# A change to a kernel

A Trainium2 kernel in Tile for eight cores. Each change is traced through the code before it is run; then its result is given, and at the end why.

## The reference

~~~python
import numpy as np
import jax
import jax.numpy as jnp
def _softmax(x, axis=-1):
    return jax.nn.softmax(x, axis=axis)
def _gelu(x):
    return jax.nn.gelu(x, approximate=True)
def _silu(x):
    return jax.nn.silu(x)
def _sigmoid(x):
    return jax.nn.sigmoid(x)
def _layernorm(x, axis=-1, eps=1e-05):
    m = jnp.mean(x, axis=axis, keepdims=True)
    v = jnp.var(x, axis=axis, keepdims=True)
    return (x - m) / jnp.sqrt(v + eps)
def _scatter_add(tgt, idx, src, axis=0):
    return tgt.at[idx].add(src)
def _segment_sum(src, seg, n):
    return jax.ops.segment_sum(src, seg, n)
kernel_name = 'mk_hybrid_d1_jaxref_r4_43a904'
def setup_float32(seed: int=0):
    np.random.seed(seed)
    _w = jnp.asarray
    def _L0_attn_a_setup():
        import jax, jax.numpy as jnp
        import numpy as np
        HIDDEN = 512
        NUM_HEADS = 16
        HEAD_DIM = HIDDEN // NUM_HEADS
        key = jax.random.key(0)
        ks = jax.random.split(key, 5)
        B, S, H = (2, 512, HIDDEN)
        qkv_bound = float(np.sqrt(6.0 / (H + 3 * H)))
        out_bound = float(np.sqrt(6.0 / (H + H)))
        return {'x': jax.random.normal(ks[0], (B, S, H), dtype=jnp.float32), 'W_qkv': jax.random.uniform(ks[1], (3 * H, H), minval=-qkv_bound, maxval=qkv_bound, dtype=jnp.float32), 'b_qkv': jnp.zeros((3 * H,), dtype=jnp.float32), 'W_out': jax.random.uniform(ks[2], (H, H), minval=-out_bound, maxval=out_bound, dtype=jnp.float32), 'b_out': jnp.zeros((H,), dtype=jnp.float32)}
    _L0_attn_a_in = _L0_attn_a_setup()
    def _L0_attn_b_setup():
        import jax, jax.numpy as jnp
        import numpy as np
        B, T, C = (4, 512, 512)
        NUM_HEADS = 16
        HEAD_SIZE = C // NUM_HEADS
        key = jax.random.key(0)
        ks = jax.random.split(key, 5)
        scale = 0.02
        return {'x': jax.random.normal(ks[0], (B, T, C), dtype=jnp.float32), 'w_qkv': jax.random.normal(ks[1], (C, 3 * NUM_HEADS * HEAD_SIZE), dtype=jnp.float32) * scale, 'b_qkv': jax.random.normal(ks[2], (3 * NUM_HEADS * HEAD_SIZE,), dtype=jnp.float32) * scale, 'w_proj': jax.random.normal(ks[3], (NUM_HEADS * HEAD_SIZE, C), dtype=jnp.float32) * scale, 'b_proj': jax.random.normal(ks[4], (C,), dtype=jnp.float32) * scale}
    _L0_attn_b_in = _L0_attn_b_setup()
    def _L0_ffn_setup():
        import jax, jax.numpy as jnp
        import numpy as np
        DIM_IN = 512
        DIM_HIDDEN = 2048
        key = jax.random.key(0)
        k_x, k_g, k_u, k_d = jax.random.split(key, 4)
        s_in = 1.0 / np.sqrt(DIM_IN)
        s_hid = 1.0 / np.sqrt(DIM_HIDDEN)
        x = jax.random.normal(k_x, (4, 512, DIM_IN), dtype=jnp.float32)
        w_gate = jax.random.uniform(k_g, (DIM_HIDDEN, DIM_IN), jnp.float32, -s_in, s_in)
        w_up = jax.random.uniform(k_u, (DIM_HIDDEN, DIM_IN), jnp.float32, -s_in, s_in)
        w_down = jax.random.uniform(k_d, (DIM_IN, DIM_HIDDEN), jnp.float32, -s_hid, s_hid)
        return {'x': x, 'w_gate': w_gate, 'w_up': w_up, 'w_down': w_down}
    _L0_ffn_in = _L0_ffn_setup()
    _d = {'L0_attn_a_x': _L0_attn_a_in['x'], 'L0_attn_a_W_qkv': _L0_attn_a_in['W_qkv'], 'L0_attn_a_b_qkv': _L0_attn_a_in['b_qkv'], 'L0_attn_a_W_out': _L0_attn_a_in['W_out'], 'L0_attn_a_b_out': _L0_attn_a_in['b_out'], 'L0_attn_b_w_qkv': _L0_attn_b_in['w_qkv'], 'L0_attn_b_b_qkv': _L0_attn_b_in['b_qkv'], 'L0_attn_b_w_proj': _L0_attn_b_in['w_proj'], 'L0_attn_b_b_proj': _L0_attn_b_in['b_proj'], 'L0_ffn_w_gate': _L0_ffn_in['w_gate'], 'L0_ffn_w_up': _L0_ffn_in['w_up'], 'L0_ffn_w_down': _L0_ffn_in['w_down']}
    _x0 = _d['L0_attn_a_x']
    _d['L0_attn_a_x'] = jax.random.normal(jax.random.fold_in(jax.random.key(0), 1), (2, 1024, 512), dtype=_x0.dtype)
    del _x0
    return _d
def reference_float32(L0_attn_a_x, L0_attn_a_W_qkv, L0_attn_a_b_qkv, L0_attn_a_W_out, L0_attn_a_b_out, L0_attn_b_w_qkv, L0_attn_b_b_qkv, L0_attn_b_w_proj, L0_attn_b_b_proj, L0_ffn_w_gate, L0_ffn_w_up, L0_ffn_w_down):
    def _L0_attn_a_ref(x, W_qkv, b_qkv, W_out, b_out):
        import jax, jax.numpy as jnp
        import numpy as np
        HIDDEN = 512
        NUM_HEADS = 16
        HEAD_DIM = HIDDEN // NUM_HEADS
        B, S, H = x.shape
        qkv = x @ W_qkv.T + b_qkv
        q, k, v = jnp.split(qkv, 3, axis=-1)
        def to_heads(t):
            return t.reshape(B, S, NUM_HEADS, HEAD_DIM).transpose(0, 2, 1, 3)
        q, k, v = (to_heads(q), to_heads(k), to_heads(v))
        scale = HEAD_DIM ** (-0.5)
        scores = jnp.einsum('bnqd,bnkd->bnqk', q, k) * scale
        causal = jnp.triu(jnp.ones((S, S), dtype=bool), k=1)
        scores = jnp.where(causal, -jnp.inf, scores)
        attn = jax.nn.softmax(scores, axis=-1)
        out = jnp.einsum('bnqk,bnkd->bnqd', attn, v)
        out = out.transpose(0, 2, 1, 3).reshape(B, S, H)
        return out @ W_out.T + b_out
    def _L0_attn_b_ref(x, w_qkv, b_qkv, w_proj, b_proj):
        import jax, jax.numpy as jnp
        import numpy as np
        B, T, C = (4, 512, 512)
        NUM_HEADS = 16
        HEAD_SIZE = C // NUM_HEADS
        b, t, c = x.shape
        h, d = (NUM_HEADS, HEAD_SIZE)
        qkv = x @ w_qkv + b_qkv
        q, k, v = jnp.split(qkv, 3, axis=-1)
        q = q.reshape(b, t, h, d).transpose(0, 2, 1, 3)
        k = k.reshape(b, t, h, d).transpose(0, 2, 1, 3)
        v = v.reshape(b, t, h, d).transpose(0, 2, 1, 3)
        scores = jnp.einsum('bhqd,bhkd->bhqk', q, k) * d ** (-0.5)
        causal = jnp.tril(jnp.ones((t, t), dtype=bool))
        scores = jnp.where(causal, scores, jnp.float32(-jnp.inf))
        attn = jax.nn.softmax(scores, axis=-1)
        out = jnp.einsum('bhqk,bhkd->bhqd', attn, v)
        out = out.transpose(0, 2, 1, 3).reshape(b, t, h * d)
        return out @ w_proj + b_proj
    def _L0_ffn_ref(x, w_gate, w_up, w_down):
        import jax, jax.numpy as jnp
        import numpy as np
        DIM_IN = 512
        DIM_HIDDEN = 2048
        gate = jnp.einsum('bsd,hd->bsh', x, w_gate)
        up = jnp.einsum('bsd,hd->bsh', x, w_up)
        gated = jax.nn.silu(gate) * up
        return jnp.einsum('bsh,dh->bsd', gated, w_down)
    x = L0_attn_a_x
    x = x + _L0_attn_a_ref(_layernorm(x, axis=-1), L0_attn_a_W_qkv, L0_attn_a_b_qkv, L0_attn_a_W_out, L0_attn_a_b_out)
    x = x + _L0_ffn_ref(_layernorm(x, axis=-1), L0_ffn_w_gate, L0_ffn_w_up, L0_ffn_w_down)
    x = x + _L0_attn_b_ref(_layernorm(x, axis=-1), L0_attn_b_w_qkv, L0_attn_b_b_qkv, L0_attn_b_w_proj, L0_attn_b_b_proj)
    x = x + _L0_ffn_ref(_layernorm(x, axis=-1), L0_ffn_w_gate, L0_ffn_w_up, L0_ffn_w_down)
    return x
_drawn_inputs = setup_float32
def setup_float32(seed=0):
    import zlib
    import numpy as np
    out = dict(_drawn_inputs(seed))
    spreads = {'L0_attn_a_b_qkv': (0.0, 0.1), 'L0_attn_a_b_out': (0.0, 0.1)}
    factors = {'L0_attn_b_b_qkv': 6.516, 'L0_attn_b_b_proj': 2.991}
    for name, (base, spread) in spreads.items():
        noise = np.random.default_rng([zlib.crc32(name.encode()), seed]).standard_normal(out[name].shape)
        drawn = base * np.exp(spread * noise) if base else spread * noise
        out[name] = jnp.asarray(drawn.astype(out[name].dtype))
    for name, factor in factors.items():
        out[name] = (out[name] * factor).astype(out[name].dtype)
    return out
def setup_inputs():
    return {k: jnp.asarray(v).astype(jnp.bfloat16) for k, v in setup_float32(0).items()}
def reference(**inputs):
    out = reference_float32(**{k: v.astype(jnp.float32) for k, v in inputs.items()})
    return jax.tree.map(lambda v: v.astype(jnp.bfloat16), out)
~~~

## The kernel

This version passes the check below.

~~~python
from concourse import mybir
import concourse.bass as bass
F32 = mybir.dt.float32
BF = mybir.dt.bfloat16
I16 = mybir.dt.int16
AF = mybir.ActivationFunctionType
ALU = mybir.AluOpType
GROUPS = [list(range(8))]
SCALE = 32 ** -0.5
def input_shard_spec():
    return {"L0_attn_a_x": ("core_a", None, None)}
def kernel(tc, ins, outs):
    nc = tc.nc
    out = outs[0]
    x = ins["L0_attn_a_x"]
    PS = bass.MemoryType.PSUM
    pid = nc.partition_id()
    seq = pid // 4
    chunk = pid % 4
    import contextlib
    es = contextlib.ExitStack()
    with es:
        con = es.enter_context(tc.tile_pool(name="con", bufs=1))
        dram = es.enter_context(tc.tile_pool(name="dram", bufs=1, space=bass.MemoryType.DRAM))
        wk = es.enter_context(tc.tile_pool(name="wk", bufs=3))
        mmp = es.enter_context(tc.tile_pool(name="mmp", bufs=3, space=PS))
        sp = es.enter_context(tc.tile_pool(name="sp", bufs=2, space=PS))
        op_ = es.enter_context(tc.tile_pool(name="op", bufs=2, space=PS))
        yp = es.enter_context(tc.tile_pool(name="yp", bufs=1, space=PS))
        ident = con.tile([128, 128], BF, name="ident")
        nc.gpsimd.memset(ident[:], 0.0)
        nc.gpsimd.affine_select(out=ident[:], in_=ident[:], pattern=[[-1, 128]], base=0, channel_multiplier=1,
                                compare_op=ALU.not_equal, fill=1.0)
        half = con.tile([128, 1], F32, name="half")
        nc.gpsimd.memset(half[:], -0.5)
        wide = con.tile([128, 4, 32], F32, name="wide")
        nc.gpsimd.memset(wide[:], -1.0)
        nc.gpsimd.affine_select(out=wide[:], in_=wide[:], pattern=[[32, 4], [1, 32]], base=0, channel_multiplier=-1,
                                compare_op=ALU.is_ge, fill=0.0)
        QB = [con.tile([128, 4, 4, 128], BF, name=f"qb{t}") for t in range(2)]
        NPD = 3
        PD = [[con.tile([128, 4, 128], BF, name=f"pd{n}{b}") for b in range(4)] for n in range(NPD)]
        nc.gpsimd.memset(QB[0][:], 0.0)
        for n in range(NPD):
            for b in range(1, 4):
                nc.gpsimd.memset(PD[n][b][:, :, 0:32 * b], 0.0)
        xs = [con.tile([128, 4, 512], BF, name=f"xs{h}") for h in range(2)]
        for n in range(4):
            (nc.scalar if n % 2 else nc.sync).dma_start(out=xs[0][:, n, :], in_=x[0, 128 * n:128 * n + 128, :])
        ba, bb = ins["L0_attn_a_b_qkv"], ins["L0_attn_b_b_qkv"]
        def bias_pp(src, n, name, eng):
            t = con.tile([128, n], BF, name=name + "b")
            eng.dma_start(out=t[:], in_=src.rearrange("(g p) -> p g", p=128))
            return t, con.tile([128, n], F32, name=name)
        def bias_bc(src, name, eng):
            t = con.tile([128, 512], BF, name=name)
            eng.dma_start(out=t[:], in_=src.rearrange("(o n) -> o n", o=1).broadcast_to([128, 512]))
            return t
        bqk_, bv, bo, wout = {}, {}, {}, {}
        bqk_["a"] = bias_pp(ba[0:1024], 8, "bqka", nc.scalar)
        bv["a"] = bias_bc(ba[1024:1536], "bva", nc.scalar)
        wqa = [con.tile([128, 4, 512], BF, name=f"wqa{i}") for i in range(3)]
        W = ins["L0_attn_a_W_qkv"]
        xob = con.tile([128, 2, 512], BF, name="xob")
        xv = x[0].rearrange("(t b c r) d -> c b r t d", t=2, b=4, c=4)
        nc.sync.dma_start_transpose(out=wqa[1][:], in_=W[512:1024, :])
        nc.sync.dma_start_transpose(out=wqa[0][:], in_=W[0:512, :])
        nc.sync.dma_start(out=xs[1][:], in_=x[0, 512:1024, :].rearrange("(n p) d -> p n d", p=128))
        nc.sync.dma_start_transpose(out=wqa[2][:], in_=W[1024:1536, :])
        for b in range(4):
            nc.scalar.dma_start(out=xob[32 * b:32 * b + 32, :, :], in_=xv[bass.ds(chunk, 1), b].rearrange("c r t d -> (c r) t d"))
        wout["a"] = con.tile([128, 4, 512], BF, name="wouta")
        wout["b"] = con.tile([128, 4, 512], BF, name="woutb")
        nc.sync.dma_start_transpose(out=wout["a"][:], in_=ins["L0_attn_a_W_out"][:, :])
        bo["a"] = bias_bc(ins["L0_attn_a_b_out"][:], "boa", nc.sync)
        bqk_["b"] = bias_pp(bb[0:1024], 8, "bqkb", nc.sync)
        bv["b"] = bias_bc(bb[1024:1536], "bvb", nc.sync)
        bo["b"] = bias_bc(ins["L0_attn_b_b_proj"][:], "bob", nc.sync)
        bqk = {l: v[1] for l, v in bqk_.items()}
        wg = con.tile([128, 4, 2048], BF, name="wg")
        wu = con.tile([128, 4, 2048], BF, name="wu")
        wd = con.tile([128, 16, 512], BF, name="wd")
        nc.sync.dma_start_transpose(out=wg[:], in_=ins["L0_ffn_w_gate"][:, :])
        nc.sync.dma_start_transpose(out=wu[:], in_=ins["L0_ffn_w_up"][:, :])
        nc.sync.dma_start_transpose(out=wd[:], in_=ins["L0_ffn_w_down"][:, :])
        wqb = con.tile([128, 4, 1536], BF, name="wqb")
        nc.sync.dma_start(out=wqb[:], in_=ins["L0_attn_b_w_qkv"].rearrange("(k p) n -> p k n", p=128))
        nc.sync.dma_start(out=wout["b"][:], in_=ins["L0_attn_b_w_proj"].rearrange("(k p) n -> p k n", p=128))
        now = [8000.0]
        def run(gen):
            for _ in gen:
                pass
        def sched(gens):
            ready = [0.0] * len(gens)
            conds = [None] * len(gens)
            live = list(range(len(gens)))
            while live:
                can = [i for i in live if conds[i] is None or conds[i]()]
                go = [i for i in can if ready[i] <= now[0]]
                if not go:
                    now[0] = min(ready[i] for i in can)
                    continue
                i = go[0]
                conds[i] = None
                step = next(gens[i], None)
                if step is None:
                    live.remove(i)
                elif callable(step):
                    conds[i] = step
                elif isinstance(step, tuple):
                    now[0] += step[0]
                    ready[i] = now[0] + step[1]
                else:
                    ready[i] = step
        events = {}
        def when(*names):
            yield lambda: all(n in events for n in names)
            yield max(events[n] for n in names)
        def fire(name, delay=0):
            events[name] = now[0] + delay
            return
            yield
        def layernorm(src, xT, box=None):
            st = wk.tile([128, 6], F32, name="st")
            mv = wk.tile([128, 2], F32, name="mv")
            ve = wk.tile([128, 1], F32, name="ve")
            rs = wk.tile([128, 1], F32, name="rs")
            xn = wk.tile([128, 512], BF, name="xnl", bufs=2)
            nc.vector.bn_stats(st[:], src)
            nc.vector.bn_aggr(mv[:], st[:])
            nc.vector.tensor_scalar(ve[:], mv[:, 1:2], 1e-5, None, op0=ALU.add)
            pw = nc.gpsimd.tensor_tensor(rs[:], ve[:], half[:], op=ALU.pow)
            if box is not None:
                box.append(pw)
            yield 0, 1600
            nc.vector.tensor_scalar(xn[:], src, mv[:, 0:1], rs[:], op0=ALU.subtract, op1=ALU.mult)
            yield 0, 600
            transpose4(xn[:], xT[:], nc.vector)
            yield 264, 600
        def after(cc, ins):
            for sig in cc.barrier_signals:
                tc.add_manual_dep(sig, ins.ins.name, mybir.DependencyInfo(
                    mybir.DependencyClass.NoSync, mybir.DependencyReason.DATA), reason="signal order")
        def transpose4(src, dst, eng):
            pt = mmp.tile([128, 4, 128], BF, name="pt", tag="mm")
            for k in range(4):
                nc.tensor.transpose(pt[:, k, :], src[:, 128 * k:128 * k + 128], ident[:])
            if eng is nc.scalar:
                nc.scalar.copy(dst, pt[:])
            else:
                nc.vector.tensor_copy(dst, pt[:])
        pdn = [0]
        def make_q(l, t, wq, xnT):
            ps = mmp.tile([128, 4, 128], F32, name="psq", tag="mm")
            for g in range(4):
                for k in range(4):
                    nc.tensor.matmul(ps[:, g, :], lhsT=wq(k, g), rhs=xnT(k), start=k == 0, stop=k == 3)
                yield 264, 0
            q = wk.tile([128, 4, 128], BF, name="q", bufs=2)
            nc.vector.tensor_tensor(q[:], ps[:], bqk[l][:, 0:4].unsqueeze(2).to_broadcast([128, 4, 128]), op=ALU.add)
            for j in range(4):
                sl = slice(32 * j, 32 * j + 32)
                nc.vector.tensor_copy(QB[t][sl, :, j, :], q[sl, :, :])
        def nosync(inst, earlier, why):
            tc.add_manual_dep(inst.ins, earlier.ins.name, mybir.DependencyInfo(
                mybir.DependencyClass.NoSync, mybir.DependencyReason.DATA), reason=why)
        def attention(l, t, KT, V, kbs, O, part=None, keep=None, slack=0):
            units = [(g, kb) for g in range(4) for kb in kbs]
            obs, Ps = {}, {}
            opener = [None]
            def scores(u):
                g, kb = u
                b = kb - 4 * t
                s = sp.tile([128, 4, 128], F32, name="s")
                if b < 0:
                    P = wk.tile([128, 4, 128], BF, name="pf", bufs=6)
                    nc.tensor.matmul(s[:], lhsT=KT(g, kb), rhs=QB[t][:, g, :, :], start=True, stop=True)
                    nc.scalar.activation(P[:], s[:], AF.Exp, scale=SCALE)
                else:
                    if b == 0:
                        pdn[0] += 1
                    P = PD[pdn[0] % NPD][b]
                    nc.tensor.matmul(s[:, :, 32 * b:], lhsT=KT(g, kb), rhs=QB[t][:, g, :, 32 * b:], start=True, stop=True)
                    nc.scalar.activation(P[:, :, 32 * b:], s[:, :, 32 * b:], AF.Exp, scale=SCALE)
                    pm = P[:, :, 32 * b:32 * b + 32]
                    nc.vector.tensor_tensor(pm.bitcast(I16), pm.bitcast(I16), mask[:], op=ALU.bitwise_and)
                Ps[u] = P
                return 512 - 128 * max(b, 0)
            def values(u):
                g, kb = u
                gp = g // 2
                if g % 2 == 0 and kb == kbs[0]:
                    obs[gp] = op_.tile([128, 8, 33], F32, name="ob", tag="acc")
                ob, P = obs[gp], Ps.pop(u)
                for j in range(4):
                    h = 4 * g + j
                    first = h % 8 == 0 and kb == kbs[0]
                    mm = nc.tensor.matmul(ob[:, h % 8, :], lhsT=P[:, j, :], rhs=V(kb, h), start=first,
                                          stop=h % 8 == 7 and kb == kbs[-1], skip_group_check=True)
                    if first:
                        opener[0] = mm
                    elif kb == kbs[0]:
                        nosync(mm, opener[0], "bank opener")
                if g % 2 == 0 or kb != kbs[-1]:
                    return
                if keep is not None:
                    nc.vector.tensor_copy(keep[gp][:], ob[:])
                    return
                acc = ob
                if part is not None:
                    acc = part[gp]
                    nc.vector.tensor_tensor(acc[:], acc[:], ob[:], op=ALU.add)
                rc = wk.tile([128, 8], F32, name="rc")
                nc.vector.reciprocal(rc[:], acc[:, :, 32])
                nc.vector.tensor_tensor(O[:, 8 * gp:8 * gp + 8, :], acc[:, :, 0:32],
                                        rc[:].unsqueeze(2).to_broadcast([128, 8, 32]), op=ALU.mult)
            LAG = 4
            for i in range(len(units) + LAG):
                pe = act = 0
                if i < len(units):
                    n = scores(units[i])
                    pe, act = n / 1.95, (n + 61) / 1.2
                else:
                    act = 400
                if i >= LAG:
                    values(units[i - LAG])
                    pe += 100
                yield pe, max(act, 330) - pe + slack
        def proj(l, O, res, dst):
            oT = wk.tile([128, 4, 128], BF, name="oT", bufs=2)
            yield 0, 600
            transpose4(O[:].rearrange("p h d -> p (h d)"), oT[:], nc.vector)
            yield 264, 600
            ps = mmp.tile([128, 512], F32, name="psy", tag="mm")
            for k in range(4):
                nc.tensor.matmul(ps[:], lhsT=oT[:, k, :], rhs=wout[l][:, k, :], start=k == 0, stop=k == 3)
            nc.vector.tensor_tensor(dst, ps[:], res, op=ALU.add)
            yield 1050, 800
        def ffn(xT, x1, dst, lag=2, start=0, dstart=0, before=None, name=None):
            y = None
            pend = []
            yield start
            def down():
                nonlocal y
                p, hh = pend.pop(0)
                if p == 0:
                    y = yp.tile([128, 512], F32, name="y")
                for i in range(2):
                    nc.tensor.matmul(y[:], lhsT=hh[:, i, :], rhs=wd[:, 2 * p + i, :], start=p + i == 0, stop=p == 7 and i == 1)
                    yield 262, 0
            for p in range(8):
                gu = mmp.tile([128, 4, 128], F32, name="gu", tag="mm")
                for w, wt in enumerate((wg, wu)):
                    for i in range(2):
                        for k in range(4):
                            nc.tensor.matmul(gu[:, 2 * w + i, :], lhsT=wt[:, k, 256 * p + 128 * i:256 * p + 128 * i + 128],
                                             rhs=xT[:, k, :], start=k == 0, stop=k == 3)
                        if (w, i) != (1, 1):
                            yield 264, 0
                th = wk.tile([128, 2, 128], F32, name="th")
                nc.scalar.activation(th[:], gu[:, 0:2, :], AF.Tanh, scale=0.5)
                sg = wk.tile([128, 2, 128], F32, name="sg")
                nc.vector.scalar_tensor_tensor(sg[:], th[:], 1.0, gu[:, 0:2, :], op0=ALU.add, op1=ALU.mult)
                hh = wk.tile([128, 2, 128], BF, name="hh", bufs=8)
                nc.vector.tensor_tensor(hh[:], sg[:], gu[:, 2:4, :], op=ALU.mult)
                yield 264, 0
                pend.append((p, hh))
                if len(pend) > lag:
                    if pend[0][0] == 0:
                        yield dstart
                        if before is not None:
                            yield from when(before)
                    yield from down()
            while pend:
                if len(pend) == 1:
                    yield 0, 700
                yield from down()
            nc.vector.scalar_tensor_tensor(dst, y[:], 0.5, x1, op0=ALU.mult, op1=ALU.add)
            if name is not None:
                yield from fire(name)
            yield 0, 800
        def newT(n):
            return con.tile([128, 4, 128], BF, name=f"xT{n}")
        xnT = [con.tile([128, 4, 512], BF, name=f"xnT{h}") for h in range(2)]
        KTa = [con.tile([128, 4, 512], BF, name=f"kta{h}") for h in range(2)]
        Va = [con.tile([128, 4, 528], BF, name=f"va{t}") for t in range(2)]
        X = [con.tile([128, 512], F32, name=f"xres{t}") for t in range(2)]
        RB = [con.tile([128, 512], F32, name=f"rb{t}") for t in range(2)]
        def prep_r(t):
            rb = nc.gpsimd.tensor_tensor(RB[t][:], xob[:, t, :], bo["a"][:], op=ALU.add)
            nosync(rb, norm[1].pw, "after the norm")
        class Norm:
            def __init__(self, t):
                self.t = t
                self.ve = wk.tile([128, 4], F32, name="ve4", bufs=2)
                self.mv = [wk.tile([128, 2], F32, name="mv4", bufs=8) for n in range(4)]
                self.rs = wk.tile([128, 4], F32, name="rs4", bufs=2)
            def stats(self, n):
                st = wk.tile([128, 6], F32, name="st")
                ve, mv = self.ve, self.mv
                nc.vector.bn_stats(st[:], xs[self.t][:, n, :])
                nc.vector.bn_aggr(mv[n][:], st[:])
                nc.vector.tensor_scalar(ve[:, n:n + 1], mv[n][:, 1:2], 1e-5, None, op0=ALU.add)
                if n % 2:
                    self.pw = nc.gpsimd.tensor_tensor(self.rs[:, n - 1:n + 1], ve[:, n - 1:n + 1], half[:].to_broadcast([128, 2]), op=ALU.pow)
            def apply(self, n):
                xn = wk.tile([128, 512], BF, name="xn", bufs=5)
                nc.vector.tensor_scalar(xn[:], xs[self.t][:, n, :], self.mv[n][:, 0:1], self.rs[:, n:n + 1], op0=ALU.subtract, op1=ALU.mult)
                return xn
        def tr_a(t, n, xn):
            transpose4(xn[:], xnT[t][:, :, 128 * n:128 * n + 128], nc.scalar)
        def xo_a(t):
            xo = wk.tile([128, 4, 128], BF, name="xo", bufs=2)
            for k in range(4):
                nc.vector.tensor_copy(xo[:, k, :].rearrange("p (b r) -> p b r", b=4),
                                      xnT[t][:, k, :].rearrange("p (b c r) -> p b c r", b=4, c=4)[:, :, bass.ds(chunk, 1), :].rearrange("p b c r -> p b (c r)"))
            return xo
        def k_a(t, eng):
            for g in range(4):
                ps = mmp.tile([128, 512], F32, name="psk", tag="mm")
                for k in range(4):
                    nc.tensor.matmul(ps[:], lhsT=wqa[1][:, k, 128 * g:128 * g + 128], rhs=xnT[t][:, k, :], start=k == 0, stop=k == 3)
                    if k < 3:
                        yield 262, 0
                if eng is nc.scalar:
                    nc.scalar.activation(KTa[t][:, g, :], ps[:], AF.Identity, bias=bqk["a"][:, 4 + g:5 + g])
                else:
                    nc.vector.tensor_scalar(KTa[t][:, g, :], ps[:], bqk["a"][:, 4 + g:5 + g], None, op0=ALU.add)
                yield 262, 0
        def v_a(t):
            for n in range(4):
                ps = mmp.tile([128, 512], F32, name="psv", tag="mm")
                for k in range(4):
                    nc.tensor.matmul(ps[:], lhsT=xnT[t][:, k, 128 * n:128 * n + 128], rhs=wqa[2][:, k, :], start=k == 0, stop=k == 3)
                    if k < 3:
                        yield 262, 0
                nc.vector.tensor_tensor(Va[t][:, n, :].rearrange("p (h d) -> p h d", d=33)[:, :, 0:32], ps[:].rearrange("p (h d) -> p h d", d=32),
                                        bv["a"][:].rearrange("p (h d) -> p h d", d=32), op=ALU.add)
                yield 262, 0
        def q_a(t, xo):
            return make_q("a", t, lambda k, g: wqa[0][:, k, 128 * g:128 * g + 128], lambda k: xo[:, k, :])
        KTf = lambda g, kb: KTa[kb // 4][:, g, 128 * (kb % 4):128 * (kb % 4) + 128]
        Vf = lambda kb, h: Va[kb // 4][:, kb % 4, 33 * h:33 * h + 33]
        KVd = [dram.tile([8, 128, 1040], BF, name=f"kvd{t}") for t in range(2)]
        Vb = Va
        ktr = [None, None]
        def kv_b(t, xT, box):
            kv = wk.tile([128, 1040], BF, name="kv", bufs=2)
            nc.gpsimd.memset(kv[:, 512:].rearrange("p (h d) -> p h d", d=33)[:, :, 32:33], 1.0)
            ps = mmp.tile([128, 4, 128], F32, name="psk2", tag="mm")
            for g in range(4):
                for k in range(4):
                    nc.tensor.matmul(ps[:, g, :], lhsT=wqb[:, k, 512 + 128 * g:640 + 128 * g], rhs=xT[:, k, :], start=k == 0, stop=k == 3)
                if g < 3:
                    yield 264, 0
            nc.vector.tensor_tensor(kv[:, 0:512].rearrange("p (g c) -> p g c", g=4), ps[:],
                                    bqk["b"][:, 4:8].unsqueeze(2).to_broadcast([128, 4, 128]), op=ALU.add)
            yield 264, 0
            ps = mmp.tile([128, 512], F32, name="psv2", tag="mm")
            for k in range(4):
                nc.tensor.matmul(ps[:], lhsT=xT[:, k, :], rhs=wqb[:, k, 1024:1536], start=k == 0, stop=k == 3)
                if k < 3:
                    yield 262, 0
            nc.vector.tensor_tensor(kv[:, 512:].rearrange("p (h d) -> p h d", d=33)[:, :, 0:32], ps[:].rearrange("p (h d) -> p h d", d=32),
                                    bv["b"][:].rearrange("p (h d) -> p h d", d=32), op=ALU.add)
            with tc.collective(replica_groups=GROUPS, shared_outs=[KVd[t][:]], sems=1) as cc:
                after(cc, box[0])
                inc = cc.remote_dma_broadcast_einops(KVd[t][:], kv[:], remote_sem=cc.sems[0], repeat="R p f -> S R p f")
                cc.wait_inc(cc.sems[0], inc, acquire=[KVd[t][:]])
            rb = nc.gpsimd.tensor_tensor(RB[t][:], X[t][:], bo["b"][:], op=ALU.add)
            nosync(rb, box[0], "after the norm")
            yield from fire(f"sent{t}")
            yield 262, 0
            yield from make_q("b", t, lambda k, g: wqb[:, k, 128 * g:128 * g + 128], lambda k: xT[:, k, :])
        def recv(t):
            src = KVd[t][bass.ds(seq * 4, 4), :, :]
            ktr[t] = wk.tile([128, 4, 512], BF, name="ktr", bufs=2)
            nc.sync.dma_start(out=ktr[t][:], in_=src[:, :, 0:512].rearrange("i p f -> p i f"))
            for i in range(4):
                nc.sync.dma_start(out=Vb[t][32 * i:32 * i + 32, :, :],
                                  in_=KVd[t][bass.ds(seq * 4 + i, 1), :, 512:].rearrange("o (b r) f -> r (o b) f", r=32))
        def sort_k(t):
            nc.vector.tensor_copy(KTa[t][:].rearrange("p g (b i r) -> p i (g b) r", i=4, r=32), ktr[t][:].rearrange("p i (n r) -> p i n r", r=32))
        def final(t, xT, box, **kw):
            yo = wk.tile([128, 512], BF, name="yo", bufs=2)
            yield from ffn(xT, X[t][:], yo[:], **kw)
            ya = wk.tile([128, 8, 512], BF, name="ya", bufs=1)
            part = [slice(64 * h, 64 * h + 64) for h in range(2)]
            with tc.collective(replica_groups=GROUPS, shared_outs=[ya[:]], sems=2) as cc:
                after(cc, box[0])
                inc = [cc.remote_dma_broadcast_einops(ya[p], yo[p], remote_sem=cc.sems[h], repeat="R p f -> S p R f") for h, p in enumerate(part)]
                for h, p in enumerate(part):
                    cc.wait_inc(cc.sems[h], inc[h], acquire=[ya[p]])
            ov = out[:, :, :].rearrange("s (t b c r) d -> t b r s c d", t=2, b=4, c=4)
            for b in range(4):
                for s in range(2):
                    eng = nc.scalar if t and s else nc.sync
                    eng.dma_start(out=ov[t, b, :, s], in_=ya[32 * b:32 * b + 32, 4 * s:4 * s + 4, :])
        def newO():
            return wk.tile([128, 16, 32], BF, name="O", bufs=2)
        from itertools import chain
        with tc.manual_schedule(engines={mybir.EngineType.PE, mybir.EngineType.Activation, mybir.EngineType.DVE}):
            warm = mmp.tile([128, 512], F32, name="warm", tag="mm")
            for _ in range(14):
                nc.tensor.matmul(warm[:], lhsT=ident[:], rhs=QB[0][:, 0, :, :], start=True, stop=True)
            norm = [Norm(t) for t in range(2)]
            xn = []
            for n in range(3):
                norm[0].stats(n)
            for n in range(4):
                if n == 2:
                    norm[0].stats(3)
                xn.append(norm[0].apply(n))
            for t in range(2):
                m = nc.gpsimd.memset(Va[t][:].rearrange("p n (h d) -> p n h d", d=33)[:, :, :, 32:33], 1.0)
                nosync(m, norm[0].pw, "after the norm")
            m = nc.gpsimd.memset(QB[1][:], 0.0)
            nosync(m, norm[0].pw, "after the norm")
            for n in range(4):
                tr_a(0, n, xn[n])
            nc.vector.tensor_copy(bqk["a"][:], bqk_["a"][0][:])
            widei = con.tile([128, 4, 32], I16, name="widei")
            nc.vector.tensor_copy(widei[:], wide[:])
            mask = con.tile([128, 4, 32], I16, name="mask")
            for h in range(4):
                nc.vector.tensor_copy(mask[:, h, :], widei[:, bass.ds(chunk, 1), :].rearrange("p o r -> p (o r)"))
            run(k_a(0, nc.scalar))
            xo = xo_a(0)
            for n in range(4):
                norm[1].stats(n)
            def first():
                yield from q_a(0, xo)
                xn = [norm[1].apply(n) for n in range(4)]
                prep_r(0)
                prep_r(1)
                fill = v_a(0)
                for n in range(4):
                    for _ in range(4):
                        yield next(fill)
                    tr_a(1, n, xn[n])
                    yield 264, 0
                yield from fill
                nc.vector.tensor_copy(bqk["b"][:], bqk_["b"][0][:])
                yield from fire("v0")
                yield from k_a(1, nc.scalar)
                yield from q_a(1, xo_a(1))
                yield from v_a(1)
                yield from fire("v1")
            xT = {n: newT(n) for n in ("a0", "a1", "b0", "b1")}
            xT["f0"], xT["f1"] = xT["a0"], xT["a1"]
            box = {n: [] for n in xT}
            Op = [wk.tile([128, 8, 33], F32, name=f"op{gp}", bufs=1) for gp in range(2)]
            def att_a0():
                yield from when("v0")
                O = newO()
                yield from attention("a", 0, KTf, Vf, range(4), O)
                yield from fire("atta0")
                yield from proj("a", O, RB[0][:], X[0][:])
                yield from layernorm(X[0][:], xT["a0"])
                yield from fire("a0")
            def att_a1():
                yield from when("v1", "atta0")
                O = newO()
                yield from attention("a", 1, KTf, Vf, range(8), O, slack=90)
                yield from fire("atta1")
                yield from proj("a", O, RB[1][:], X[1][:])
                yield from layernorm(X[1][:], xT["a1"])
                yield from fire("a1")
            def ffn_a0():
                yield from when("a0")
                yield from ffn(xT["a0"], X[0][:], X[0][:], lag=6, start=31000, dstart=39000, name="y0")
                yield from layernorm(X[0][:], xT["b0"], box["b0"])
                yield from kv_b(0, xT["b0"], box["b0"])
            def ffn_a1():
                yield from when("a1")
                yield from ffn(xT["a1"], X[1][:], X[1][:], before="y0", name="y1")
                yield from layernorm(X[1][:], xT["b1"], box["b1"])
                yield from kv_b(1, xT["b1"], box["b1"])
                yield from fire("q1")
            def att_b0():
                yield from when("sent0", "atta1")
                recv(0)
                yield from fire("kv0", max(4000, events["sent0"] + 13000 - now[0]))
                yield from when("kv0")
                sort_k(0)
                O = newO()
                yield 0, 700
                yield from attention("b", 0, KTf, Vf, range(4), O)
                yield from fire("attb0")
                yield from proj("b", O, RB[0][:], X[0][:])
                yield from layernorm(X[0][:], xT["f0"], box["f0"])
                yield from fire("f0")
            def att_b1():
                yield from when("attb0", "q1")
                yield from attention("b", 1, KTf, Vf, range(4), None, keep=Op)
                yield from when("sent1")
                recv(1)
                yield from fire("kv1", max(4000, events["sent1"] + 13000 - now[0]))
                yield from when("kv1")
                sort_k(1)
                O = newO()
                yield 0, 700
                yield from attention("b", 1, KTf, Vf, range(4, 8), O, part=Op)
                yield from proj("b", O, RB[1][:], X[1][:])
                yield from layernorm(X[1][:], xT["f1"], box["f1"])
                yield from fire("f1")
            def ffn_b0():
                yield from when("f0", "y1")
                yield from final(0, xT["f0"], box["f0"], name="z0")
            def ffn_b1():
                yield from when("f1")
                yield from final(1, xT["f1"], box["f1"], before="z0")
            sched([att_a0(), first(), att_a1(), ffn_a0(), ffn_a1(), att_b0(), att_b1(), ffn_b0(), ffn_b1()])
~~~

## The check

Each version is built for the chip and then run in the instruction-level simulator with its race detector on. The run must end, and the outputs must be finite and agree with the reference within bounds. A version can fail by a data race, a semaphore race, a deadlock, NaN or inf, wrong values, a read of memory that it has not written, or a refusal by the build. The simulator fills memory that was never written with NaN and refuses most reads of bytes that still belong to an earlier tile. Tile gives a tile its slot at its first write; tiles of one tag take their slots in the order in which the code first writes them, while other ready work may be reordered; a deadlock over slots is found when the kernel is built.

## Change 1, to the kernel above

~~~diff
--- before.py
+++ after.py
@@ -56,9 +56,8 @@
             t = con.tile([128, 512], BF, name=name)
             eng.dma_start(out=t[:], in_=src.rearrange("(o n) -> o n", o=1).broadcast_to([128, 512]))
             return t
-        bqk_, bv, bo, wout = {}, {}, {}, {}
-        bqk_["a"] = bias_pp(ba[0:1024], 8, "bqka", nc.scalar)
-        bv["a"] = bias_bc(ba[1024:1536], "bva", nc.scalar)
+        bqk_, bo, wout = {}, {}, {}
+        bqk_["a"] = bias_pp(ba[:], 12, "bqka", nc.scalar)
         wqa = [con.tile([128, 4, 512], BF, name=f"wqa{i}") for i in range(3)]
         W = ins["L0_attn_a_W_qkv"]
         xob = con.tile([128, 2, 512], BF, name="xob")
@@ -73,8 +72,7 @@
         wout["b"] = con.tile([128, 4, 512], BF, name="woutb")
         nc.sync.dma_start_transpose(out=wout["a"][:], in_=ins["L0_attn_a_W_out"][:, :])
         bo["a"] = bias_bc(ins["L0_attn_a_b_out"][:], "boa", nc.sync)
-        bqk_["b"] = bias_pp(bb[0:1024], 8, "bqkb", nc.sync)
-        bv["b"] = bias_bc(bb[1024:1536], "bvb", nc.sync)
+        bqk_["b"] = bias_pp(bb[:], 12, "bqkb", nc.sync)
         bo["b"] = bias_bc(ins["L0_attn_b_b_proj"][:], "bob", nc.sync)
         bqk = {l: v[1] for l, v in bqk_.items()}
         wg = con.tile([128, 4, 2048], BF, name="wg")
@@ -221,7 +219,7 @@
                     n = scores(units[i])
                     pe, act = n / 1.95, (n + 61) / 1.2
                 else:
-                    act = 400
+                    act = 150
                 if i >= LAG:
                     values(units[i - LAG])
                     pe += 100
@@ -286,8 +284,20 @@
         Va = [con.tile([128, 4, 528], BF, name=f"va{t}") for t in range(2)]
         X = [con.tile([128, 512], F32, name=f"xres{t}") for t in range(2)]
         RB = [con.tile([128, 512], F32, name=f"rb{t}") for t in range(2)]
+        boe = con.tile([128, 512], F32, name="boe")
+        def out_bias(l):
+            bvr = wk.tile([128, 4, 128], BF, name="bvr", tag="q", bufs=2)
+            nc.vector.tensor_copy(bvr[:], bqk_[l][0][:, 8:12].unsqueeze(2).to_broadcast([128, 4, 128]))
+            yield 0, 700
+            ps = mmp.tile([128, 512], F32, name="psb", tag="mm")
+            for k in range(4):
+                nc.tensor.matmul(ps[:], lhsT=bvr[:, k, :], rhs=wout[l][:, k, :], start=k == 0, stop=k == 3)
+                if k < 3:
+                    yield 262, 0
+            nc.vector.tensor_tensor(boe[:], ps[:], bo[l][:], op=ALU.add)
+            yield 262, 0
         def prep_r(t):
-            rb = nc.gpsimd.tensor_tensor(RB[t][:], xob[:, t, :], bo["a"][:], op=ALU.add)
+            rb = nc.gpsimd.tensor_tensor(RB[t][:], xob[:, t, :], boe[:], op=ALU.add)
             nosync(rb, norm[1].pw, "after the norm")
         class Norm:
             def __init__(self, t):
@@ -307,8 +317,8 @@
                 xn = wk.tile([128, 512], BF, name="xn", bufs=5)
                 nc.vector.tensor_scalar(xn[:], xs[self.t][:, n, :], self.mv[n][:, 0:1], self.rs[:, n:n + 1], op0=ALU.subtract, op1=ALU.mult)
                 return xn
-        def tr_a(t, n, xn):
-            transpose4(xn[:], xnT[t][:, :, 128 * n:128 * n + 128], nc.scalar)
+        def tr_a(t, n, xn, eng):
+            transpose4(xn[:], xnT[t][:, :, 128 * n:128 * n + 128], eng)
         def xo_a(t):
             xo = wk.tile([128, 4, 128], BF, name="xo", bufs=2)
             for k in range(4):
@@ -334,8 +344,7 @@
                     nc.tensor.matmul(ps[:], lhsT=xnT[t][:, k, 128 * n:128 * n + 128], rhs=wqa[2][:, k, :], start=k == 0, stop=k == 3)
                     if k < 3:
                         yield 262, 0
-                nc.vector.tensor_tensor(Va[t][:, n, :].rearrange("p (h d) -> p h d", d=33)[:, :, 0:32], ps[:].rearrange("p (h d) -> p h d", d=32),
-                                        bv["a"][:].rearrange("p (h d) -> p h d", d=32), op=ALU.add)
+                nc.scalar.copy(Va[t][:, n, :].rearrange("p (h d) -> p h d", d=33)[:, :, 0:32], ps[:].rearrange("p (h d) -> p h d", d=32))
                 yield 262, 0
         def q_a(t, xo):
             return make_q("a", t, lambda k, g: wqa[0][:, k, 128 * g:128 * g + 128], lambda k: xo[:, k, :])
@@ -361,13 +370,12 @@
                 nc.tensor.matmul(ps[:], lhsT=xT[:, k, :], rhs=wqb[:, k, 1024:1536], start=k == 0, stop=k == 3)
                 if k < 3:
                     yield 262, 0
-            nc.vector.tensor_tensor(kv[:, 512:].rearrange("p (h d) -> p h d", d=33)[:, :, 0:32], ps[:].rearrange("p (h d) -> p h d", d=32),
-                                    bv["b"][:].rearrange("p (h d) -> p h d", d=32), op=ALU.add)
+            nc.scalar.copy(kv[:, 512:].rearrange("p (h d) -> p h d", d=33)[:, :, 0:32], ps[:].rearrange("p (h d) -> p h d", d=32))
             with tc.collective(replica_groups=GROUPS, shared_outs=[KVd[t][:]], sems=1) as cc:
                 after(cc, box[0])
                 inc = cc.remote_dma_broadcast_einops(KVd[t][:], kv[:], remote_sem=cc.sems[0], repeat="R p f -> S R p f")
                 cc.wait_inc(cc.sems[0], inc, acquire=[KVd[t][:]])
-            rb = nc.gpsimd.tensor_tensor(RB[t][:], X[t][:], bo["b"][:], op=ALU.add)
+            rb = nc.gpsimd.tensor_tensor(RB[t][:], X[t][:], boe[:], op=ALU.add)
             nosync(rb, box[0], "after the norm")
             yield from fire(f"sent{t}")
             yield 262, 0
@@ -401,15 +409,13 @@
         from itertools import chain
         with tc.manual_schedule(engines={mybir.EngineType.PE, mybir.EngineType.Activation, mybir.EngineType.DVE}):
             warm = mmp.tile([128, 512], F32, name="warm", tag="mm")
-            for _ in range(14):
+            for _ in range(7):
                 nc.tensor.matmul(warm[:], lhsT=ident[:], rhs=QB[0][:, 0, :, :], start=True, stop=True)
             norm = [Norm(t) for t in range(2)]
             xn = []
-            for n in range(3):
+            for n in range(4):
                 norm[0].stats(n)
             for n in range(4):
-                if n == 2:
-                    norm[0].stats(3)
                 xn.append(norm[0].apply(n))
             for t in range(2):
                 m = nc.gpsimd.memset(Va[t][:].rearrange("p n (h d) -> p n h d", d=33)[:, :, :, 32:33], 1.0)
@@ -417,7 +423,7 @@
             m = nc.gpsimd.memset(QB[1][:], 0.0)
             nosync(m, norm[0].pw, "after the norm")
             for n in range(4):
-                tr_a(0, n, xn[n])
+                tr_a(0, n, xn[n], nc.vector if n == 2 else nc.scalar)
             nc.vector.tensor_copy(bqk["a"][:], bqk_["a"][0][:])
             widei = con.tile([128, 4, 32], I16, name="widei")
             nc.vector.tensor_copy(widei[:], wide[:])
@@ -431,19 +437,20 @@
             def first():
                 yield from q_a(0, xo)
                 xn = [norm[1].apply(n) for n in range(4)]
-                prep_r(0)
-                prep_r(1)
                 fill = v_a(0)
                 for n in range(4):
                     for _ in range(4):
                         yield next(fill)
-                    tr_a(1, n, xn[n])
+                    tr_a(1, n, xn[n], nc.vector)
                     yield 264, 0
                 yield from fill
-                nc.vector.tensor_copy(bqk["b"][:], bqk_["b"][0][:])
                 yield from fire("v0")
+                xo1 = xo_a(1)
                 yield from k_a(1, nc.scalar)
-                yield from q_a(1, xo_a(1))
+                yield from out_bias("a")
+                prep_r(0)
+                prep_r(1)
+                yield from q_a(1, xo1)
                 yield from v_a(1)
                 yield from fire("v1")
             xT = {n: newT(n) for n in ("a0", "a1", "b0", "b1")}
@@ -473,6 +480,8 @@
                 yield from kv_b(0, xT["b0"], box["b0"])
             def ffn_a1():
                 yield from when("a1")
+                nc.vector.tensor_copy(bqk["b"][:], bqk_["b"][0][:])
+                yield from out_bias("b")
                 yield from ffn(xT["a1"], X[1][:], X[1][:], before="y0", name="y1")
                 yield from layernorm(X[1][:], xT["b1"], box["b1"])
                 yield from kv_b(1, xT["b1"], box["b1"])
~~~

### Trace

1. The diff, in order.
 - `bqk_` tiles grow from 8 to 12 columns, and `bv` goes.
 - In `attention`, `act` in tail steps becomes 150. This feeds only the Python scheduler.
 - New `boe` [128,512] F32, one copy. New `out_bias` with `bvr` (tag q, 2 slots) and `psb` (tag mm).
 - `prep_r` and `kv_b` read `boe` in place of `bo[l]`.
 - `tr_a` takes an engine. V evacuations become `nc.scalar.copy`.
 - Warm matmuls drop from 14 to 7, and `stats(3)` moves earlier.
 - `first()` runs `xo_a(1)` earlier, then `out_bias("a")`, then `prep_r`.
 - The `bqk["b"]` copy and `out_bias("b")` move into `ffn_a1`, after `a1`.

2. Is the algebra right? The softmax weights of a row sum to one after the divide by column 32, so the V bias adds `bv` to O and `bv @ wout` to the projection. Column 8+k, partition p, of the 12-column tile holds bias 1024+128k+p. `bvr[:, k, :]` repeats it over 128 columns, and `lhsT.T @ rhs` over four k gives the same row on all partitions. `wout` uses the same k,p split. The algebra holds.

3. Are the operands legal? `psb` is 512 fp32, one bank by the Trainium skill's PSUM page. VectorE adds PSUM `ps` and SBUF `bo`, which is one PSUM input. GpSimd reads only SBUF (`xob`, `X`, `boe`). ScalarE reads PSUM and writes SBUF in the V copies. The `bqk["a"]` copy is 12 to 12 columns. These close.

4. Does `boe` hold layer a when `prep_r` is written? The calls in `first()` are `yield from out_bias("a")`, `prep_r(0)`, `prep_r(1)`, in one generator, so yes. Is `RB[0]` written before `proj` of `att_a0` reads it? That needs the order of `sched`, which is deterministic: `go[0]` takes the lowest ready index.

5. Clock of `sched`. It begins at 8000. `first` spends 4×264, then 16×262 + 4×264, so `v0` fires at 14304. The same call runs to the first `k_a` yield, so now is 14566. Left in `first`: 15 K steps, a 700 wait, 4 bias steps, 4 Q, 16 V.
 `att_a0` has 16 units plus 4 tail steps. Gaps are 215, 174, 199, 264 in the first group; later groups have 115, 74, 99, 164, and tails 230. Fills from `first` run 1, 1, 1, 2, then one per step, so the 15 K steps are used by step 13. The 700 wait covers steps 14, 15 and part of 16. Four bias steps fill steps 16 to 19. `atta0` fires near 24203 with 20 steps left in `first`. The next call of `first` writes both `prep_r`, about 1650 before `proj` writes its add. The question of step 4 closes.

6. When do `v1` and `a0` come? From `atta0`, the waits 600, 600, 800, 1600, 600 take 3, 3, 4, 7, 3 fills, exactly 20. `att_a0` then does its last 264 and waits 600; `first` fires `v1` at the start of that wait. `att_a1` unit 0 has 262.6 of PE and a gap of 305, and nothing fills it. Unit 1 starts 567.5 after `v1`; `a0` fires 830 after `v1`, just after unit 1's PE time. `ffn_a0` starts there, since 31000 has passed.

7. How much of `ffn_a0` is done at `atta1`? It has 32 gate/up steps and 16 down steps, 48 in all. `att_a1` offers units 1 to 3 with gap 305, two fills each, 6. Units 4 to 31 have gaps 205, 164, 189 or 254, one fill each, 28. Four tails have `max(150, 330) - 100 + 90` = 320, two fills each, 8. The total is 42. `dstart` 39000 has passed when it is reached, after 28 steps. Six down steps remain.

8. From `atta1` (call it 0), both chains:
 - 0: `proj` waits 600; three fills bring 786. Transposes to 1050, ready 1650.
 - One fill to 1312; then `yield 0, 700`, ready 2012.
 - 1650: `proj` matmuls to 2700, ready 3500. Two last downs to about 3224, `y0`, ready 4024.
 - 3500: layernorm of `att_a1`, ready 5100. 4024: layernorm of `ffn_a0`, ready 5624.
 - 5100: ready 5700. 5624: ready 6224.
 - 5700: 264, ready 6564. 6224: 264, ready 7088.
 - 6564: `a1` fires. `ffn_a1` writes the `bqk["b"]` copy and `bvr`, then `yield 0, 700`, ready 7264.
 - 7088: `kv_b(0)` starts.

9. Is `bqk["b"]` written before `kv_b(0)` reads it? It is written at 6564, and the bias add over `bqk["b"][:, 4:8]` comes after three 264 steps, at 7880. It closes.

10. Is `boe` rewritten for layer b before `kv_b(0)` reads it? The `kv_b` yields are all `264, 0` and `262, 0`, so `ffn_a0` is ready again at once. It has index 3 and `ffn_a1` index 4, so `go[0]` keeps picking `ffn_a0`. K takes 7088 to 8144, V three more steps to 8930. Then `RB[t][:], X[t][:], boe[:]` is written. `ffn_a1`, ready since 7264, has not issued one matmul of `psb`, and its `boe` add comes later still.
 Tile follows the order in which code writes accesses. The read of `boe` therefore takes layer a's contents, and the later add becomes a write-after-read that waits. No race and no unwritten read arises, since the bytes are valid but belong to layer a.

11. Size of the error. `RB[0]` becomes X + boe(a) and goes straight into `X[0]` through `proj("b", ...)`. Layer a has `b_out` of spread 0.1 and a folded V bias near 0.1 through `W_out`. Layer b has `b_proj` about 0.06 and a folded part about 0.06. The difference is about 0.16 per element on every t=0 token, half of the output, against values of order one. `kv_b(1)` follows `out_bias("b")` in `ffn_a1` itself, so t=1 is right.

12. Remaining places. The ones column of `Va` is a separate memset, and the copies touch only 0:32. `warm` is never read, so seven matmuls change no value. `xo_a(1)` follows all four `tr_a(1, ...)`. `bvr` in tag q is read by its own matmuls before two later q tiles need its slot. These close.

13. Weighing. The stale `boe` in `kv_b(0)` follows from the deterministic trace order. The margin is over 1000 of scheduler time: `boe` could be written at 8050 at best, against a `kv_b` start at 7088. The expected failure is finite but wrong output on half the tokens.

Verdict before the run: it gives wrong values (chance of passing: 10 in 100).

### Result

The version gave wrong values.

~~~text
AssertionError: relative error 1.121180e-01 > 2e-2
assert 0.11211803643081786 < 0.02
~~~

## Trying a fix

Step 10 found this fault: `kv_b(0)` is written with `boe` still holding layer a's row, hence relative error 1.121180e-01 against the bound 2e-2. The repair has to write `out_bias("b")` before `kv_b(0)`, and `ffn_a0` itself is the generator whose order guarantees that.

~~~diff
--- before.py
+++ after.py
@@ -477,10 +477,10 @@
                 yield from when("a0")
                 yield from ffn(xT["a0"], X[0][:], X[0][:], lag=6, start=31000, dstart=39000, name="y0")
+                nc.vector.tensor_copy(bqk["b"][:], bqk_["b"][0][:])
+                yield from out_bias("b")
                 yield from layernorm(X[0][:], xT["b0"], box["b0"])
                 yield from kv_b(0, xT["b0"], box["b0"])
             def ffn_a1():
                 yield from when("a1")
-                nc.vector.tensor_copy(bqk["b"][:], bqk_["b"][0][:])
-                yield from out_bias("b")
                 yield from ffn(xT["a1"], X[1][:], X[1][:], before="y0", name="y1")
                 yield from layernorm(X[1][:], xT["b1"], box["b1"])
~~~

Layer b's bias now precedes `kv_b(0)` in one generator. By the scheduler's clock it is complete near 5800 after `atta1`, before `a1`, so `kv_b(1)` also reads it. Both `prep_r` reads were written before `atta0`'s projection, so layer a is kept. `psb` plus a `gu` and one transpose fit the three `mm` slots, and `bvr` meets no live `q`. Remaining risk is an order effect elsewhere that the wrong values hid; it looks small. Chance of passing: 90 in 100.

The patched version passed the check.

The pass confirms that the late refill of `boe` was the fault; the patched version was not run on a chip. It cures the fault for `kv_b(0)`: the copy and `out_bias("b")` now precede it in `ffn_a0`. In exchange the 700 + 4×262 = 1748 of `out_bias("b")` on the scheduler's clock now stands in `ffn_a0`, ahead of the layernorm that precedes `kv_b(0)`. For `kv_b(1)` the clock alone still sets the order, because `y0` fires before the refill; an event fired after `out_bias("b")` in `ffn_a0`, with a `when` on it in `ffn_a1` before `kv_b(1)`, would fix that order.

## Why change 1 failed

Tile takes dependences in the order in which the code writes accesses, so a reader written before the refill of a shared tile keeps the old contents, and the refill merely waits behind it. This rule comes from Tile's ordering. Before the change, `bo["a"]`, `bo["b"]`, `bv["a"]` and `bv["b"]` were separate tiles, each loaded once, so no order between generators could give a layer the wrong bias. A chip would be harmed too, since the built program itself orders the stale read first.

The trace in hindsight. The verdict was right, and step 10 decided it. Step 9's doubt is real in kind, since `bqk["b"]` was also ordered only by the clock; the recount gives 6564 against 7880, so it closed, and in the patched version the copy stands before `kv_b(0)` in the same generator. False in step 13: the "margin is over 1000". The 8050 stands: from `bvr` at 6564 and ready 7264, three 262 steps give 7264 + 786 = 8050 with the engine to itself. But 8050 less 7088 is 962, and 7088 is only the start of `kv_b`; the read comes at 7088 + 4×264 + 3×262 = 8930, so on an idle engine the add would come first. What decides is the list order of step 10. Step 5's "about 1650" is also short: with the fills that step 6 counts, `proj` writes its add 792 + 264 + 788 = 1844 after `atta0`; nothing turns on it. The pass of the patched version settles the stale bias; the size in step 11 was an estimate.

To carry over. When a per-layer tile becomes one tile refilled for the next layer, and its refill and its reader sit in different generators of a clock-driven trace, look for an event or a shared generator that puts the refill before the read; a gap in the modelled clock is no such order.
